# A change to a kernel

A Trainium2 kernel in raw Bass. Each change is traced through the code before it is run; then its result is given, and at the end why.

## The inputs

From the reference program:

~~~python
kernel_name = 'mk_flamingo_gated_d4_seqx_r8_5fb62d'
~~~

The reference program's inputs, by name, type and shape:

~~~text
x: float32 [4, 256, 256]
itok_BxS_13_99985: int32 [4, 256]
ctx_2048: float32 [4, 256, 256]
mask_Bx1xSxS_fk0: float32 [4, 1, 256, 256]
g_xattn: float32 [4]
g_ffn: float32 [4]
L0_ffn_gate_w: float32 [32, 256]
L0_ffn_Wg: float32 [32, 256, 96]
L0_ffn_Wu: float32 [32, 256, 96]
L0_ffn_Wd: float32 [32, 96, 256]
L0_ffn_cWg: float32 [16, 256, 128]
L0_ffn_cWu: float32 [16, 256, 128]
L0_ffn_cWd: float32 [16, 128, 256]
L1_xattn_Wq: float32 [256, 256]
L1_xattn_bq: float32 [256]
L1_xattn_Wkv: float32 [256, 512]
L1_xattn_bkv: float32 [512]
L1_xattn_Wp: float32 [256, 256]
L1_xattn_bp: float32 [256]
L1_ffn_gate_weight: float32 [128, 256]
L1_ffn_gate_up_proj: float32 [48, 192, 256]
L1_ffn_down_proj: float32 [48, 256, 96]
L1_ffn_old_to_new: int32 [128]
L2_xattn_Wq: float32 [256, 256]
L2_xattn_Wk: float32 [256, 256]
L2_xattn_Wv: float32 [256, 256]
L2_xattn_Wo: float32 [256, 256]
L2_xattn_gate: float32 [1, 32, 1, 1]
L2_ffn_gate_w: float32 [2, 256]
L2_ffn_w_gate: float32 [2, 1024, 256]
L2_ffn_w_up: float32 [2, 1024, 256]
L2_ffn_w_down: float32 [2, 256, 1024]
L3_ffn_w_gate: float32 [256, 8]
L3_ffn_w_gate_up: float32 [8, 256, 256]
L3_ffn_w_down: float32 [8, 128, 256]
L3_ffn_w_sh_gate_up: float32 [256, 1024]
L3_ffn_w_sh_down: float32 [512, 256]
~~~

## The kernel

This version passes the check below. Parts that the changes do not touch are left out, as marked.

~~~python
from contextlib import ExitStack
import numpy as np
import concourse.bass as bass
from concourse import mybir
F32 = mybir.dt.float32
F16 = mybir.dt.float16
I16 = mybir.dt.int16
I32 = mybir.dt.int32
ALU = mybir.AluOpType
ACT = mybir.ActivationFunctionType
AX = mybir.AxisListType
RMAX = bass.bass_isa.ReduceOp.max
P = 128
D = 256
KT = D // P
B, S = 4, 256
T = B * S
NT = T // P
HALF = 512
LAYERS = 8
FFN = {0: (0, 8), 1: (8, 40), 5: (48, 16), 7: (64, 12)}
BLOCKS = 76
SELECTED = [1]
SEL_BLOCKS = max(FFN[l][1] for l in SELECTED)
# ... lines 25 to 31 left out
ROUTER = {1: (0, 32, 4), 3: (32, 128, 8), 5: (160, 2, 1), 7: (162, 8, 2)}
ROUTER_COLS = 170
KEPT = 48
CAP = 96
INTER3 = 96
QUAD = 4
QUADS = KEPT // QUAD
CHUNKS = QUAD * CAP // P
QS = QUAD * CAP
# ... lines 41 to 45 left out
XS = 16.0
WS = 64.0
CS = 256.0
HS = 16.0
GS = 256.0
KS = 64.0
XW = 1.0 / (XS * WS)
CW = 1.0 / (CS * WS)
# ... lines 54 to 56 left out
BIG = 3.0e38
# ... lines 58 to 87 left out
def build(nc, w_blocks, w_experts, w_router, w_attn, x_in, ctxt, tok_ids, mask, g_all, l2_bias_rows, l2_bias_v,
          l4_gate, o2n_col, o2n_row, k_sel, k_rope, k_ident, k_ident16, k_tri, k_iota, k_slot, k_pick, out):
    ctx = ExitStack()
    with ctx:
        def sb(name, shape, dt=F32):
            return ctx.enter_context(nc.sbuf_tensor(name, shape, dt))
        def sem(name):
            return ctx.enter_context(nc.semaphore(name))
        s2_all = ctx.enter_context(nc.psum_tensor("s2_all", [P, 6, 512], F32))
        bank = [s2_all[:, i, :] for i in range(6)]
        s2 = [s2_all[:, 2 * i:2 * i + 2, :].rearrange("p a k -> p (a k)") for i in range(S2_BUFS)]
        bank += [ctx.enter_context(nc.psum_tensor(f"bank{i}", [P, 512], F32)) for i in range(6, 8)]
        bank16 = [b[:, :].bitcast(F16) for b in bank]
# ... lines 101 to 105 left out
        c_hi = sb("c_hi", [P, KT, T], F16)
        c_lo = sb("c_lo", [P, KT, T], F16)
# ... lines 108 to 114 left out
        sel = sb("sel", [P, SEL_BLOCKS * P], F16)
# ... lines 116 to 123 left out
        ident16 = sb("ident16", [P, P], F16)
        zeros16 = sb("zeros16", [P, HALF], F16)
# ... lines 126 to 135 left out
        scratch = sb("scratch", [P, 3])
        weights = sb("weights", [P, NT, 64])
        wsplit = sb("wsplit", [P, NT, P], F16)
# ... lines 139 to 141 left out
        small = sb("small", [P, 8, P])
        region = sb("region", [P, 6 * NT * D])
        R = NT * D
# ... lines 145 to 147 left out
        LGW = P + 8
        logits = region[:, 0:NT * LGW].rearrange("p (t e) -> p t e", t=NT)
        replaced = region[:, NT * LGW:2 * NT * LGW].rearrange("p (t e) -> p t e", t=NT)
        expo = region[:, 2 * NT * LGW:2 * NT * LGW + NT * P].rearrange("p (t e) -> p t e", t=NT)
        o = 2 * NT * LGW + NT * P
        old3 = region[:, o:o + NT * 3 * P // 2].bitcast(F16).rearrange("p (a t e) -> p a t e", a=3, t=NT)
        o += NT * 3 * P // 2
        old3t = region[:, o:o + 3 * T // 2].bitcast(F16).rearrange("p (a t) -> p a t", a=3)
# ... lines 156 to 162 stand in the diff
        o2n_f = region[:, o + 3 * P + 1:o + 3 * P + 2]
        iota = region[:, o + 3 * P + 2:o + 3 * P + 2 + KEPT]
        o += 3 * P + 2 + KEPT
# ... lines 166 to 173 stand in the diff
        xq6 = region[:, 3 * R:3 * R + R // 2].bitcast(F16).rearrange("p (t d) -> p t d", t=NT)
        cq6 = region[:, 3 * R + R // 2:4 * R].bitcast(F16).rearrange("p (k t) -> p k t", k=KT)
        qn = region[:, 0:R].rearrange("p (t d) -> p t d", t=NT)
        kn = region[:, R:2 * R].rearrange("p (t d) -> p t d", t=NT)
        akn = region[:, 4 * R:5 * R].rearrange("p (t d) -> p t d", t=NT)
# ... lines 179 to 185 stand in the diff
        bias_v = sb("bias_v", [P, KT])
        rope = sb("rope", [P, 2, 2, L4_DIM])
        gate4 = sb("gate4", [P, L4_HEADS])
        ag = sb("ag", [P, 16 * T], F16)
# ... lines 190 to 217 left out
        scale_g = [small[:, 6, s * 64:(s + 1) * 64].rearrange("p (a t h) -> p a t h", a=2, t=NT)
                   for s in range(2)]
        slot_no = sb("slot_no", [P, CAP])
        pick3 = sb("pick3", [P, CHUNKS, 2])
        w_slot = sb("w_slot", [P, 2, CHUNKS])
# ... lines 223 to 229 stand in the diff
              for b in range(2)]
        silu3 = [ffbuf[0:INTER3, b * QS:(b + 1) * QS] for b in range(2)]
        hid3 = [ffbuf[0:INTER3, (2 + b) * QS:(3 + b) * QS] for b in range(2)]
        y16 = [ffbuf[:, 4 * QS + b * CHUNKS * D:4 * QS + (b + 1) * CHUNKS * D].bitcast(F16)
               .rearrange("p (a c d) -> p a c d", a=2, c=CHUNKS) for b in range(2)]
# ... lines 235 to 276 left out
        m_old = sem("m_old")
        m_oldt = sem("m_oldt")
        m_oldc = sem("m_oldc")
        m_new = sem("m_new")
        m_pick = sem("m_pick")
# ... lines 282 to 286 left out
        a2_vt = sem("a2_vt")
# ... lines 288 to 296 left out
        a4_c = sem("a4_c")
        a4_ce = sem("a4_ce")
        a4_ready = sem("a4_ready")
        a4_mask = sem("a4_mask")
        a4_gate = sem("a4_gate")
# ... lines 302 to 324 left out
        a4_aexp = sem("a4_aexp")
        a4_alo = sem("a4_alo")
# ... lines 327 to 333 stand in the diff
        s3_hot = sem("s3_hot")
        s3_hot_t = [sem(f"s3_hot_t{b}") for b in range(2)]
# ... lines 336 to 338 left out
        s3_ws = sem("s3_ws")
# ... lines 340 to 349 left out
        we_land = [sem(f"we_land{j}") for j in range(QUAD)]
# ... lines 351 to 381 left out
        def resident_part(n):
            name, k, c = resident[n]
            src, hi, lo, scale = {"c": (ctxf, c_hi, c_lo, CS), "aw": (awf, aw_hi, aw_lo, WS),
# ... lines 385 to 387 left out
        def _(sp):
# ... lines 389 to 420 left out
            def turn_heads4(g, kind):
                s = g % 2
                src, dst = staging[kind][s], turned[s][kind]
# ... lines 424 to 489 left out
        def _(pool):
# ... lines 491 to 556 left out
            def attention4():
# ... lines 558 to 585 left out
                def adapter_values():
# ... lines 587 to 594 left out
                    part = w[:, :, 0:last].rearrange("p k (h d) -> p k h d", d=L4_DIM)
# ... lines 596 to 614 left out
                def adapter_maximum(m):
# ... lines 616 to 618 left out
                    src = small[:, 0, c:c + 8].rearrange("p (t h) -> p t h", t=2).unsqueeze(3)
# ... lines 620 to 630 left out
                ones = L4_DIM
# ... lines 632 to 688 left out
        def _(pe):
# ... lines 690 to 708 left out
            def router(l):
                c0, ne, _ = ROUTER[l]
                for i in range(NT):
                    pairs = [(*x_tile(i)[k], rw_hi[:, k, c0:c0 + ne], rw_lo[:, k, c0:c0 + ne]) for k in range(KT)]
                    m = mm3(bank[(6 if l in EXPERTS else 4) + i // 4][:, (i % 4) * P:(i % 4) * P + ne], pairs)
                m.then_inc(s_logit, 1)
            def transpose_weights(l):
                f = SELECTED.index(l)
                pe.wait_ge(s_ws, f + 1)
# ... lines 718 to 737 stand in the diff
                    c = slice(i * KEPT, (i + 1) * KEPT)
                    for j in range(i + 1):
# ... lines 740 to 745 stand in the diff
                def gate_up(it, k, fresh):
                    s, h = k // 2, k % 2
# ... lines 748 to 758 left out
                def combine(it, k):
# ... lines 760 to 763 left out
                    nc.tensor.matmul(bank[2 * h + 2 - PRODUCTS[l]][:, :], w, cwt[:, h * HALF:(h + 1) * HALF],
                                     start=True, stop=True, skip_group_check=True).then_inc(s_cw, 1)
# ... lines 766 to 777 left out
                pe.wait_ge(s_sel, 16 * (SELECTED.index(l) + 1))
                pe.wait_ge(s_cwt, SELECTED.index(l) + 1)
                for b in range(4, 8):
                    nc.tensor.matmul(bank[b][:, :], zeros16[:, 0:P], zeros16[:, :], start=True, stop=True,
                                     skip_group_check=True)
# ... lines 783 to 796 left out
                    with pe.Fori(it0 + 1, it1 - 1) as it:
                        iteration(it, False, False)
# ... lines 799 to 815 stand in the diff
                            pe.wait_ge(s3_gl, 2 * (q - 1) + k + 1)
                        if k == 0:
                            pe.wait_ge(s3_hot, CHUNKS * (q + 1))
                        for i in range(NT):
# ... lines 820 to 832 stand in the diff
                    if q:
                        pe.wait_ge(s3_yl, CHUNKS * q)
                        pe.wait_ge(we_lo, QUAD * q)
                    else:
                        pe.wait_ge(we_first, QUAD)
# ... lines 838 to 863 left out
                def chunk_ready(q, c):
                    pe.wait_ge(s3_yl, CHUNKS * q + c + 1)
                    pe.wait_ge(s3_hot_t[q % 2], 16 * CHUNKS * (q // 2 + 1))
# ... lines 867 to 872 left out
                def combine_last(q):
                    for c in range(CHUNKS):
                        chunk_ready(q, c)
                    for h in range(2):
                        for i in range(4 * h, 4 * h + 4):
                            for c in range(CHUNKS):
                                m = add_tile(q, c, i)
                        m.then_inc(s3_half, 1)
# ... lines 881 to 890 stand in the diff
                combine_last(QUADS - 1)
            def ffn_out(l):
# ... lines 893 to 932 left out
            def c_tile(i):
                return [(c_hi[:, k, i * P:(i + 1) * P], c_lo[:, k, i * P:(i + 1) * P]) for k in range(KT)]
            def project(tile, bank0, name, done, copied=None):
                w0 = AW_COLS[name]
                for i in range(NT):
                    if copied is not None and i % 2 == 0:
                        pe.wait_ge(copied, i // 2 + 1)
                    pairs = [(*tile(i)[k], aw_hi[:, k, w0:w0 + D], aw_lo[:, k, w0:w0 + D]) for k in range(KT)]
                    m = mm3(bank[bank0 + i // 2][:, (i % 2) * D:(i % 2 + 1) * D], pairs)
                    if i % 2:
                        m.then_inc(done, 1)
# ... lines 944 to 953 left out
            def context2():
                project(c_tile, 0, "l2k", a2_k)
                w0 = AW_COLS["l2v"]
                for b in range(4):
                    c, h = b // 2, b % 2
                    pairs = [(aw_hi[:, k, w0 + c * P:w0 + (c + 1) * P], aw_lo[:, k, w0 + c * P:w0 + (c + 1) * P],
                              c_hi[:, k, h * HALF:(h + 1) * HALF], c_lo[:, k, h * HALF:(h + 1) * HALF])
                             for k in range(KT)]
                    pe.wait_ge(a2_ke, b + 1)
                    m = mm3(bank[b][:, :], pairs)
# ... lines 964 to 970 stand in the diff
                project(x_tile, 0, "l2q", a2_q)
                pe.wait_ge(a2_vi, 1)
# ... lines 973 to 1026 left out
            def attention4():
                project(x_tile, 4, "l4k", a4_p)
# ... lines 1029 to 1090 left out
                def adapter_values(k, parts):
# ... lines 1092 to 1099 left out
                    for qt in parts:
# ... lines 1101 to 1103 left out
                        if whole(k):
                            for kt in range(2):
                                w = kt * S + qt * P
                                mm = nc.tensor.matmul(o, pa_t[n_whole(k) % PA_BUFS][:, w:w + P],
                                                      av_w[:, 2 * b + kt, vw], start=(kt == 0), stop=(kt == 1),
                                                      skip_group_check=True)
# ... lines 1110 to 1132 left out
            def fp8_gemm():
                for h in range(2):
# ... lines 1135 to 1142 left out
                    for i in range(4 * h, 4 * h + 4):
                        b = i // 2
                        for k in range(KT):
                            m = nc.tensor.matmul(bank[i][:, k * D:(k + 1) * D], xt_hi[:, k, i * P:(i + 1) * P],
                                                 cq6[:, k, b * D:(b + 1) * D], start=True, stop=True,
                                                 skip_group_check=True)
# ... lines 1149 to 1151 left out
            for l in range(NLAYERS):
# ... lines 1153 to 1156 left out
                if l in SELECTED or l == 3:
                    router(l)
# ... lines 1159 to 1168 stand in the diff
                    attention2()
                if l == 4:
# ... lines 1171 to 1174 left out
        def _(act):
# ... lines 1176 to 1178 left out
            def transpose_xn(l):
                n = XT_ORDER.index(l)
                for b in range(4):
                    act.wait_ge(xt_ps, 4 * n + b + 1)
                    nc.scalar.activation(xt_hi[:, b // 2, (b % 2) * HALF:(b % 2 + 1) * HALF], bank[b][:, :],
                                         ACT.Copy, scale=XS).then_inc(xt_h, 1)
            def router(l):
                n = list(ROUTER).index(l)
                ne = ROUTER[l][1]
                act.wait_ge(s_rexp_in, n + 1)
                nc.scalar.activation(expo[:, :, 0:ne], expo[:, :, 0:ne], ACT.Exp).then_inc(s_rexp, 1)
            def ffn(l):
# ... lines 1191 to 1193 left out
                def gate(it, k, fresh):
# ... lines 1195 to 1198 left out
                    nc.scalar.activation(silu[:, h, :], bank[2 * h][:, :], ACT.Silu, scale=XW).then_inc(s_silu, 1)
# ... lines 1200 to 1216 left out
            def ffn_out(l):
# ... lines 1218 to 1225 left out
                def hidden(n):
# ... lines 1227 to 1230 left out
                    nc.scalar.activation(hid_hi[:, h, :], hid[:, h, :], ACT.Copy).then_inc(s_hh, 1)
# ... lines 1232 to 1234 left out
                for n in range(halves):
# ... lines 1236 to 1240 left out
                    if l == 0 and n < UNITS:
                        if n == 0:
                            act.wait_ge(s_const, 16 * LOADS)
                        src, hi, lo, scale = resident_part(n)
                        nc.scalar.activation(hi, src, ACT.Copy, scale=scale).then_inc(s_setup_act, 1)
            def tokens3():
                act.wait_ge(ln_xn, 4 * NT)
                nc.scalar.activation(x16[0], xn[:, :, :], ACT.Copy, scale=XS).then_inc(s3_xh, 1)
            def experts3():
                def gather_high(q):
                    for k in range(KT):
# ... lines 1252 to 1254 left out
                        nc.scalar.activation(xe[q % 2][:, 0, k, :], bank[2 + k][:, 0:QS], ACT.Copy).then_inc(s3_gh, 1)
                def weights_high(q):
                    for e in range(QUAD * q, QUAD * (q + 1)):
                        act.wait_ge(we_land[e % QUAD], 16 * (q + 1))
                        if q > 1:
                            act.wait_ge(s3_y, CHUNKS * (q - 1))
# ... lines 1261 to 1266 stand in the diff
                        act.wait_ge(s3_hid, q - 1)
                    nc.scalar.activation(silu3[q % 2], bank[0][0:INTER3, 0:QS], ACT.Silu, scale=XW).then_inc(s3_silu, 1)
                    act.wait_ge(s3_hid, q + 1)
                    if q > 1:
                        act.wait_ge(s3_y, CHUNKS * (q - 1))
                    nc.scalar.activation(hid_hi[0:INTER3, q % 2, 0:QS], hid3[q % 2], ACT.Copy).then_inc(s3_hh, 1)
# ... lines 1273 to 1275 left out
                    for c in range(CHUNKS):
                        act.wait_ge(s3_y, CHUNKS * q + (2, 3, 3)[c])
                        act.wait_ge(s3_ws, q + 1)
                        if c == 2:
                            act.wait_ge(s3_yl, CHUNKS * q + 1)
                        if q > 1:
                            act.wait_ge(s3_c, q - 1)
                        nc.scalar.activation(y16[q % 2][:, 0, c, :], bank[c % 2][:, (c // 2) * D:(c // 2 + 1) * D], ACT.Copy,
                                             scale=w_slot[:, q % 2, c:c + 1]).then_inc(s3_yh, 1)
            def output_projection(l):
                for b in range(4):
                    act.wait_ge(G[l, "ot"], b + 1)
# ... lines 1288 to 1298 stand in the diff
                    nc.scalar.activation(kraw[:, 2 * b:2 * b + 2, :].rearrange("p t d -> p (t d)"), bank[b][:, :],
                                         ACT.Copy, scale=CW).then_inc(a2_ke, 1)
                for b in range(4):
                    act.wait_ge(a2_v, b + 1)
                    c, h = b // 2, b % 2
                    nc.scalar.activation(vt[:, c, h * HALF:(h + 1) * HALF], bank[b][:, :], ACT.Identity,
                                         bias=bias_v[:, c:c + 1], scale=CW).then_inc(a2_vt, 1)
            def attention2():
# ... lines 1307 to 1311 left out
                def copy_group(g, s, n):
                    act.wait_ge(G[2, "tp"], g * 2 + (n + 1))
                    nc.scalar.activation(turned[s][n], bank16[7], ACT.Copy).then_inc(G[2, "te"], 1)
                for n in range(2):
                    copy_group(0, 0, n)
                for n in range(L2_ALL):
# ... lines 1318 to 1322 left out
                    nc.scalar.activation(p2[n % P2_BUFS], s2[n % S2_BUFS], ACT.Exp,
                                         bias=small[:, 1, s * L2_UNITS + v:s * L2_UNITS + v + 1],
                                         scale=scale_g[s][:, 0, i, h:h + 1],
# ... lines 1326 to 1330 left out
            def attention4():
# ... lines 1332 to 1370 left out
                for n in range(L4_ALL + ADAPTER_LAG):
# ... lines 1372 to 1383 left out
                    if n < L4_ALL and act_casts(n):
# ... lines 1385 to 1387 left out
                        nc.scalar.activation(p4_hl[n % HL_BUFS][:, 0:HALF], p4[n % P4_BUFS].rearrange("p h k -> p (h k)"),
                                             ACT.Copy).then_inc(a4_hia, 1)
# ... lines 1390 to 1400 left out
            def selector_load(l):
                first, blocks = FFN[l]
                act.dma_start(sel[:, 0:blocks * P], k_sel[:, first * P:(first + blocks) * P]).then_inc(s_sel, 16)
            for l in range(NLAYERS):
                norm(l)
                if l == 0:
                    act.wait_ge(s_first, 16 * FIRST_LOADS)
                    nc.scalar.activation(g_tanh[:, :], g_raw[:, :], ACT.Tanh).then_inc(s_setup_act, 1)
                if l in SELECTED:
                    selector_load(l)
                if l == 3:
# ... lines 1412 to 1415 left out
                    act.dma_start(tri, k_tri).then_inc(s_map, 16)
                    act.dma_start(slot_no[:, :], k_slot.partition_broadcast(P)).then_inc(s_map, 16)
                    act.dma_start(pick3[:, :, :], k_pick).then_inc(s_map, 16)
# ... lines 1419 to 1440 stand in the diff
                    attention2()
                if l == 4:
# ... lines 1443 to 1446 left out
        def _(dve):
            n_own = [0]
            def link(ins):
                n_own[0] += 1
                ins.then_inc(s_v, 1)
                dve.wait_ge(s_v, n_own[0])
# ... lines 1453 to 1457 left out
            def norm(l):
# ... lines 1459 to 1463 left out
                for i in range(NT):
                    nc.vector.tensor_scalar(xn[:, i, :], x[:, i, :], moments[:, i, 0:1], rstd[:, i:i + 1],
                                            ALU.subtract, ALU.mult).then_inc(ln_xn, 1)
# ... lines 1467 to 1488 left out
            def router(l, part):
                n = list(ROUTER).index(l)
                _, ne, top = ROUTER[l]
                pad = max(ne, 8)
# ... lines 1493 to 1498 stand in the diff
                        link(nc.vector.memset(logits[:, :, ne:pad], -BIG))
# ... lines 1500 to 1533 stand in the diff
                    for i in range(NT):
                        m = nc.vector.match_replace(replaced[:, i, 0:pad + 8], top8[:, i, :], logits[:, i, 0:pad + 8],
                                                    -BIG / 2)
                    link(m)
                    link(nc.vector.tensor_tensor(replaced[:, :, 0:ne], replaced[:, :, 0:ne], logits[:, :, 0:ne],
                                                 ALU.not_equal))
                if part == 3:
# ... lines 1541 to 1547 stand in the diff
                    link(nc.vector.tensor_scalar(inv, inv, g_ffn[:, l:l + 1] if l in EXPERTS else GS, None, ALU.mult))
                    dst = expo[:, :, 0:ne] if l == 3 else weights[:, :, 0:ne]
                    link(nc.vector.tensor_tensor(dst, expo[:, :, 0:ne], inv.unsqueeze(2).broadcast_to([P, NT, ne]),
                                                 ALU.mult))
                if part == 3 and l == 1:
# ... lines 1553 to 1585 stand in the diff
                    for e in range(2):
                        ins = nc.vector.tensor_tensor(w_slot[:, q % 2, :], w_slot[:, q % 2, :], w_pair[:, :, e], ALU.add)
                        if e == 0:
                            link(ins)
                    ins.then_inc(s3_ws, 1)
                def weights_low(q):
                    for e in range(QUAD * q, QUAD * (q + 1)):
                        hi, lo = expert_weights(e)
                        dve.wait_ge(we_hi, e - QUAD + 1)
                        nc.vector.scalar_tensor_tensor(out=lo, in0=w_in[:, e % QUAD, 0:EW], scalar=WS, in1=hi, op0=ALU.mult,
                                                       op1=ALU.subtract).then_inc(we_lo, 1)
                def one_hot(q):
                    if q > 1:
                        dve.wait_ge(s3_g, 2 * (q - 1))
                        dve.wait_ge(s3_hot_t[q % 2], 16 * CHUNKS * (q // 2))
                    for c in range(CHUNKS):
                        split_at = CAP - 32 * c
                        for e, s0, s1, n0 in ((c, 0, split_at, 32 * c), (c + 1, split_at, P, 0)):
                            n = s1 - s0
                            m = nc.vector.tensor_tensor(
                                hot[q % 2][:, c, :, s0:s1],
                                key3[:, :, QUAD * q + e:QUAD * q + e + 1].broadcast_to([P, NT, n]),
# ... lines 1608 to 1619 stand in the diff
                    nc.vector.scalar_tensor_tensor(out=hid3[q % 2], in0=bank[1][0:INTER3, 0:QS], scalar=XW * HS,
                                                   in1=silu3[q % 2], op0=ALU.mult, op1=ALU.mult).then_inc(s3_hid, 1)
                    dve.wait_ge(s3_hh, q + 1)
                    nc.vector.tensor_tensor(hid_lo[0:INTER3, q % 2, 0:QS], hid3[q % 2], hid_hi[0:INTER3, q % 2, 0:QS],
                                            ALU.subtract).then_inc(s3_hl, 1)
# ... lines 1625 to 1627 left out
                    for c in range(CHUNKS):
                        dve.wait_ge(s3_yh, CHUNKS * q + c + 1)
                        nc.vector.scalar_tensor_tensor(out=y16[q % 2][:, 1, c, :], in0=bank[c % 2][:, (c // 2) * D:(c // 2 + 1) * D],
                                                       scalar=w_slot[:, q % 2, c:c + 1], in1=y16[q % 2][:, 0, c, :],
                                                       op0=ALU.mult, op1=ALU.subtract).then_inc(s3_yl, 1)
# ... lines 1633 to 1678 left out
            def ffn_out(l):
# ... lines 1680 to 1708 left out
                def low_part(n):
                    src, hi, lo, scale = resident_part(n)
# ... lines 1711 to 2003 left out
            nc.vector.memset(small[:, :, :], 0.0).then_inc(s_setup, 1)
# ... lines 2005 to 2007 left out
            for l in range(NLAYERS):
                norm(l)
                if l in XT_ORDER:
# ... lines 2011 to 2021 stand in the diff
                if l in EXPERTS:
                    ffn_out(l)
# ... lines 2024 to 2029 left out
            nc.vector.memset(small[:, 7, 0:1], 0.0).then_inc(ln_var, LAYERS + 1 - NLAYERS)
NLAYERS = 8
RUN_BLOCKS = max(f + n for l, (f, n) in FFN.items() if l < NLAYERS)
def selector():
    sel = np.zeros((P, BLOCKS * P), np.float16)
    def put(l, rows):
        c = FFN[l][0] * P + np.arange(len(rows))
        sel[rows, c] = 1.0
# ... lines 2038 to 2050 left out
def kernel(**inputs):
# ... lines 2052 to 2061 left out
        return np.concatenate([cols(gate), down if up is None else cols(up), down], axis=2)
# ... lines 2063 to 2089 left out
    arrays = {
# ... lines 2091 to 2103 left out
        "o2n_row": a["L1_ffn_old_to_new"].reshape(P),
        "k_sel": selector(),
# ... lines 2106 to 2112 stand in the diff
    }
    nc = _bacc.Bacc("TRN2", target_bir_lowering=False, num_devices=1)
# ... lines 2115 to 2124 left out
~~~

## The check

Each version is built for the chip and then run in the instruction-level simulator with its race detector on. The run must end, and the outputs must be finite and agree with the reference within bounds. A version can fail by a data race, a semaphore race, a deadlock, NaN or inf, wrong values, a read of memory that it has not written, or a refusal by the build. The simulator fills memory that was never written with NaN and refuses most reads of bytes that still belong to an earlier tile. The race detector takes semaphore waits and drains, with what follows from them, as order. Queue order serves between TensorE's matmuls and transposes, except in the row-tile case below; on another engine it does not order a compute instruction's write after an earlier compute instruction's read, whatever the distance. It also counts as data races, when nothing orders them, two engines on one PSUM bank and 32-partition quadrant, reads included; two matmuls from different row tiles of one tiling mode into one bank and quadrant; and two Pool instructions in which different Q7 cores both read or both write the same 16 partitions, the cores being counted from each operand's start partition. A wait on an engine's compute instruction covers its earlier compute instructions. Most reads of SBUF or PSUM bytes last written under another tensor's name are refused, padding included.

## Change 1, to the kernel above

~~~diff
--- before.py
+++ after.py
@@ -156,7 +156,6 @@
         o += 3 * T // 2
         picks = region[:, o:o + NT * KEPT // 2].bitcast(F16).rearrange("p (t e) -> p t e", t=NT)
         o += NT * KEPT // 2
-        keep = region[:, o:o + P]
         drop = region[:, o + P:o + 2 * P]
         o2n_r = region[:, o + 2 * P:o + 3 * P].bitcast(I32)
         o2n_c = region[:, o + 3 * P:o + 3 * P + 1].bitcast(I32)
@@ -166,8 +165,6 @@
         o2n_map = region[:, o:o + KEPT // 2].bitcast(F16)
         o += KEPT // 2
         tri = region[:, o:o + P].bitcast(F16)
-        o += P
-        new_w = region[:, o:o + NT * KEPT].rearrange("p (t e) -> p t e", t=NT)
         q6 = region[:, 0:R]
         e6 = region[:, R:2 * R]
         ctx6 = region[:, 2 * R:3 * R]
@@ -179,7 +176,7 @@
         avn = region[:, 5 * R:6 * R].rearrange("p (t d) -> p t d", t=NT)
         tmp = region[:, 3 * R:4 * R].rearrange("p (t d) -> p t d", t=NT)
         vint = region[:, 3 * R:3 * R + R // 2].bitcast(F16).rearrange("p (k t) -> p k t", k=KT)
-        v16 = region[:, 4 * R:4 * R + R // 2].bitcast(F16).rearrange("p (t d) -> p t d", t=NT)
+        v16 = region[:, 2 * R:2 * R + R // 2].bitcast(F16).rearrange("p (t d) -> p t d", t=NT)
         on = xn
         cmax = sb("cmax", [P, 2, 16])
         bias_rows = sb("bias_rows", [P, 3, D])
@@ -223,7 +220,7 @@
         w_pair = sb("w_pair", [P, CHUNKS, 2])
         g3 = sb("g3", [P, 1])
         key3 = cwt[:, 0:2 * NT * KEPT].bitcast(F32).rearrange("p (t e) -> p t e", t=NT)
-        x16 = [c[:, :, :].rearrange("p k t -> p (k t)").rearrange("p (t d) -> p t d", t=NT) for c in (c_hi, c_lo)]
+        x16 = [sel[:, a * NT * D:(a + 1) * NT * D].rearrange("p (t d) -> p t d", t=NT) for a in range(2)]
         hot = [ag[:, 3 * b * T:3 * (b + 1) * T].rearrange("p (c t s) -> p c t s", c=CHUNKS, t=NT) for b in range(2)]
         hot_t = [ag[:, (6 + 3 * b) * T:(9 + 3 * b) * T].rearrange("p (c t) -> p c t", c=CHUNKS) for b in range(2)]
         xe = [ag[:, 12 * T + 4 * b * QS:12 * T + 4 * (b + 1) * QS].rearrange("p (a k s) -> p a k s", a=2, k=KT)
@@ -327,7 +324,6 @@
         a4_ahi = sem("a4_ahi")
         a4_apv = sem("a4_apv")
         p2_turned = [sem(f"p2_turned{j}") for j in range(P2_BUFS)]
-        s3_key = sem("s3_key")
         s3_w = sem("s3_w")
         s3_xh = sem("s3_xh")
         s3_x = sem("s3_x")
@@ -718,20 +714,18 @@
                 for i in range(NT):
                     m = nc.tensor.transpose(bank16[6][:, i * P:(i + 1) * P], wsplit[:, i, :], ident16[:, :])
                 m.then_inc(s_cwt_ps, 1)
-            def turn_experts():
-                pe.wait_ge(m_old, 1)
-                for a in range(3):
-                    for i in range(NT):
-                        m = nc.tensor.transpose(bank16[4 + a][:, i * P:(i + 1) * P], old3[:, a, i, :], ident16[:, :])
-                m.then_inc(m_oldt, 1)
-            def map_experts():
-                pe.wait_ge(m_oldc, 1)
-                for i in range(NT):
-                    t = slice(i * P, (i + 1) * P)
-                    c = slice(i * KEPT, (i + 1) * KEPT)
-                    nc.tensor.matmul(bank[7][:, c], old3t[:, 0, t], o2n_map, start=True, stop=False)
-                    nc.tensor.matmul(bank[7][:, c], old3t[:, 1, t], o2n_map, start=False, stop=True)
-                    m = nc.tensor.matmul(bank[4][:, c], old3t[:, 2, t], o2n_map, start=True, stop=True)
+            def turn_picks():
+                for h in range(2):
+                    pe.wait_ge(m_old, h + 1)
+                    for i in range(4 * h, 4 * h + 4):
+                        m = nc.tensor.transpose(bank16[6][:, i * P:(i + 1) * P], old3[:, 2, i, :], ident16[:, :])
+                    m.then_inc(m_oldt, 1)
+            def count_picks():
+                for h in range(2):
+                    pe.wait_ge(m_oldc, h + 1)
+                    for i in range(4 * h, 4 * h + 4):
+                        m = nc.tensor.matmul(bank[7][:, i * KEPT:(i + 1) * KEPT], old3t[:, 2, i * P:(i + 1) * P], o2n_map,
+                                             start=True, stop=True)
                 m.then_inc(m_new, 1)
                 pe.wait_ge(m_pick, 1)
                 for i in range(NT):
@@ -740,6 +734,20 @@
                         m = nc.tensor.matmul(bank[5][:, c], tri[:, 0:P] if j == i else tri[:, P:2 * P],
                                              picks[:, j, :], start=(j == 0), stop=(j == i))
                 m.then_inc(m_cum, 1)
+            def turn_weights():
+                pe.wait_ge(m_old, 3)
+                for a in range(2):
+                    for i in range(NT):
+                        m = nc.tensor.transpose(bank16[4 + 2 * a][:, i * P:(i + 1) * P], old3[:, a, i, :], ident16[:, :])
+                m.then_inc(m_oldt, 1)
+            def map_weights():
+                pe.wait_ge(m_oldc, 3)
+                for i in range(NT):
+                    t = slice(i * P, (i + 1) * P)
+                    c = slice(i * KEPT, (i + 1) * KEPT)
+                    nc.tensor.matmul(bank[7][:, c], old3t[:, 0, t], o2n_map, start=True, stop=False)
+                    m = nc.tensor.matmul(bank[7][:, c], old3t[:, 1, t], o2n_map, start=False, stop=True)
+                m.then_inc(m_new, 1)
             def ffn(l):
                 first, blocks = FFN[l]
                 it0, it1 = first // RING, (first + blocks) // RING
@@ -799,17 +807,21 @@
                 iteration(it1 - 1, False, True)
                 down(it1 - 1, UNITS - 1)
             def experts3():
-                turn_experts()
-                map_experts()
-                pe.wait_ge(s3_key, 1)
-                for b in range(4, 8):
-                    nc.tensor.matmul(bank[b][:, :], zeros16[:, 0:P], zeros16[:, :], start=True, stop=True,
-                                     skip_group_check=True)
+                turn_picks()
+                count_picks()
                 pe.wait_ge(s3_x, 1)
-                pe.wait_ge(s3_w, 1)
+                def slot_weights(q):
+                    for c in range(CHUNKS):
+                        e = QUAD * q + c
+                        o = QS + 4 * CHUNKS * (q % 2) + 4 * c
+                        for i in range(NT):
+                            w = wsplit[:, i, :].rearrange("p (a e) -> p a e", a=2)[:, :, e:e + 2]
+                            m = nc.tensor.matmul(bank[2][:, o:o + 4], hot[q % 2][:, c, i, :], w,
+                                                 start=False, stop=(i == NT - 1), skip_group_check=True)
+                    return m
                 def gather(q):
                     v = hot[q % 2]
-                    if q:
+                    if q > 1:
                         pe.wait_ge(s3_ws, q)
                     for k in range(KT):
                         if q:
@@ -820,13 +832,11 @@
                             for a in range(2):
                                 m = nc.tensor.matmul(bank[2 + k][:, 0:QS], x16[a][:, i, k * P:(k + 1) * P], v[:, :, i, :],
                                                      start=(i + a == 0), stop=(i + a == NT), skip_group_check=True)
-                        if k == 0:
-                            for c in range(CHUNKS):
-                                e = QUAD * q + c
-                                for i in range(NT):
-                                    w = wsplit[:, i, :].rearrange("p (a e) -> p a e", a=2)[:, :, e:e + 2]
-                                    m = nc.tensor.matmul(bank[2][:, QS + 4 * c:QS + 4 * c + 4], v[:, c, i, :], w,
-                                                         start=False, stop=(i == NT - 1), skip_group_check=True)
+                        if k == 0 and q:
+                            if q == 1:
+                                pe.wait_ge(s3_w, 1)
+                                slot_weights(0)
+                            m = slot_weights(q)
                         m.then_inc(s3_g, 1)
                 def gate_up(q):
                     pe.wait_ge(s3_gl, 2 * q + 2)
@@ -881,10 +891,17 @@
                     nc.tensor.matmul(bank[0][:, 0:1], zeros16[:, 0:P], zeros16[:, 0:1], start=True, stop=True,
                                      skip_group_check=True).then_inc(s3_c, 1)
                 gather(0)
+                turn_weights()
                 for q in range(QUADS):
                     gate_up(q)
+                    if q == 0:
+                        map_weights()
                     if q + 1 < QUADS:
                         gather(q + 1)
+                    if q == 0:
+                        for b in range(4, 8):
+                            nc.tensor.matmul(bank[b][:, :], zeros16[:, 0:P], zeros16[:, :], start=True, stop=True,
+                                             skip_group_check=True)
                     down(q)
                     if q:
                         combine(q - 1)
@@ -964,7 +981,7 @@
                     m.then_inc(a2_v, 1)
                 pe.wait_ge(a2_vt, 4)
             def context4():
-                project(c_tile, 0, "l4k", a4_c)
+                project(c_tile, 0, "l4k", a4_c, copied=a2_vt)
                 project(c_tile, 0, "l4v", a4_c, copied=a4_ce)
                 pe.wait_ge(a4_ce, 8)
             def attention2():
@@ -1159,10 +1176,10 @@
                 if l == 1:
                     context2()
                 if l == 3:
-                    context4()
                     experts3()
                 if l in SELECTED:
                     ffn(l)
+                    context4()
                 if l in EXPERTS:
                     ffn_out(l)
                 if l == 2:
@@ -1261,6 +1278,10 @@
                         nc.scalar.activation(expert_weights(e)[0], w_in[:, e % QUAD, 0:EW], ACT.Copy, scale=WS
                                              ).then_inc(we_hi, 1)
                 gather_high(0)
+                act.wait_ge(m_oldt, 3)
+                for a in range(2):
+                    m = nc.scalar.activation(old3t[:, a, :], bank16[4 + 2 * a], ACT.Copy)
+                m.then_inc(m_oldc, 1)
                 for q in range(QUADS):
                     act.wait_ge(s3_u, q + 1)
                     if q > 1:
@@ -1288,11 +1309,12 @@
                     k, c = b // 2, slice((b % 2) * HALF, (b % 2 + 1) * HALF)
                     nc.scalar.activation(xt_hi[:, k, c], bank[b][:, :], ACT.Identity,
                                          scale=small[:, 3, 64 + k:65 + k] if l == 2 else CS).then_inc(G[l, "oh"], 1)
-            def context4(n):
-                for b in range(4):
-                    act.wait_ge(a4_c, 4 * n + b + 1)
-                    nc.scalar.activation((akn, avn)[n][:, 2 * b:2 * b + 2, :].rearrange("p t d -> p (t d)"), bank[b][:, :],
-                                         ACT.Copy, scale=CW * (KS, 1.0)[n]).then_inc(a4_ce, 1)
+            def context4():
+                for n in range(2):
+                    for b in range(4):
+                        act.wait_ge(a4_c, 4 * n + b + 1)
+                        nc.scalar.activation((akn, avn)[n][:, 2 * b:2 * b + 2, :].rearrange("p t d -> p (t d)"), bank[b][:, :],
+                                             ACT.Copy, scale=CW * (KS, 1.0)[n]).then_inc(a4_ce, 1)
             def context2():
                 for b in range(4):
                     act.wait_ge(a2_k, b + 1)
@@ -1419,22 +1441,21 @@
                 if l in XT_ORDER:
                     transpose_xn(l)
                 if l == 3:
-                    nc.scalar.activation(gate4[:, :], gate4[:, :], ACT.Tanh).then_inc(a4_gate, 1)
-                    context4(0)
+                    tokens3()
+                    for h in range(2):
+                        act.wait_ge(m_oldt, h + 1)
+                        c = slice(h * HALF, (h + 1) * HALF)
+                        nc.scalar.activation(old3t[:, 2, c], bank16[6][:, c], ACT.Copy).then_inc(m_oldc, 1)
                 if l in SELECTED or l == 3:
                     router(l)
                 if l == 1:
                     context2()
                 if l == 3:
-                    context4(1)
-                    tokens3()
-                    act.wait_ge(m_oldt, 1)
-                    for a in range(3):
-                        m = nc.scalar.activation(old3t[:, a, :], bank16[4 + a], ACT.Copy)
-                    m.then_inc(m_oldc, 1)
                     experts3()
+                    nc.scalar.activation(gate4[:, :], gate4[:, :], ACT.Tanh).then_inc(a4_gate, 1)
                 if l in SELECTED:
                     ffn(l)
+                    context4()
                 if l in EXPERTS:
                     ffn_out(l)
                 if l == 2:
@@ -1493,6 +1514,15 @@
                 b0 = 6 if l in EXPERTS else 4
                 top8 = small[:, 0, 0:64].rearrange("p (t e) -> p t e", t=NT)
                 total, inv = small[:, 1, 0:NT], small[:, 2, 0:NT]
+                def picks_old():
+                    for h in range(2):
+                        t = slice(4 * h, 4 * h + 4)
+                        for i in range(4 * h, 4 * h + 4):
+                            m = nc.vector.match_replace(replaced[:, i, 0:pad + 8], top8[:, i, :], logits[:, i, 0:pad + 8],
+                                                        -BIG / 2)
+                        link(m)
+                        nc.vector.tensor_tensor(old3[:, 2, t, :], replaced[:, t, 0:ne], logits[:, t, 0:ne],
+                                                ALU.not_equal).then_inc(m_old, 1)
                 if part == 0:
                     link(nc.vector.memset(logits[:, :, pad:pad + 8], BIG))
                     if pad > ne:
@@ -1500,34 +1530,33 @@
                 if part == 0 and l == 3:
                     dve.wait_ge(s_map, 16 * 6)
                     link(nc.vector.tensor_copy(drop, o2n_r))
-                    link(nc.vector.tensor_scalar(keep, drop, -1.0, None, ALU.not_equal))
-                    link(nc.vector.tensor_scalar(drop, keep, -1.0, BIG, ALU.add, ALU.mult))
+                    link(nc.vector.tensor_scalar(drop, drop, -1.0, -BIG, ALU.is_equal, ALU.mult))
                     link(nc.vector.tensor_copy(o2n_f, o2n_c))
                     link(nc.vector.tensor_scalar(o2n_map, iota, o2n_f, None, ALU.is_equal))
                 if part == 1:
                     dve.wait_ge(s_logit, n + 1)
                     for b in range(2):
-                        m = nc.vector.tensor_scalar(logits[:, 4 * b:4 * b + 4, 0:ne],
-                                                    bank[b0 + b][:, :].rearrange("p (t e) -> p t e", t=4)[:, :, 0:ne],
-                                                    XW, None, ALU.mult)
+                        src = bank[b0 + b][:, :].rearrange("p (t e) -> p t e", t=4)[:, :, 0:ne]
+                        if l == 3:
+                            m = nc.vector.scalar_tensor_tensor(out=logits[:, 4 * b:4 * b + 4, 0:ne], in0=src, scalar=XW,
+                                                               in1=drop.unsqueeze(1).broadcast_to([P, 4, ne]),
+                                                               op0=ALU.mult, op1=ALU.add)
+                        else:
+                            m = nc.vector.tensor_scalar(logits[:, 4 * b:4 * b + 4, 0:ne], src, XW, None, ALU.mult)
                     link(m)
                     if l in EXPERTS:
                         nc.vector.memset(scratch[:, 0:1], 0.0).then_inc(s_lgr, 1)
-                if part == 1 and l == 3:
-                    for i in range(NT):
-                        m = nc.vector.tensor_tensor(logits[:, i, 0:ne], logits[:, i, 0:ne], keep, ALU.mult)
-                    link(m)
-                    for i in range(NT):
-                        m = nc.vector.tensor_tensor(logits[:, i, 0:ne], logits[:, i, 0:ne], drop, ALU.add)
-                    link(m)
                 if part == 1:
                     for i in range(NT):
                         m = nc.vector.max(top8[:, i, :], logits[:, i, 0:pad])
                     link(m)
+                if part == (2 if l == 3 else 1):
+                    if l == 3:
+                        picks_old()
                     nc.vector.tensor_tensor(expo[:, :, 0:ne], logits[:, :, 0:ne],
                                             top8[:, :, 0:1].broadcast_to([P, NT, ne]), ALU.subtract
                                             ).then_inc(s_rexp_in, 1)
-                if part == 2:
+                if part == 2 and l != 3:
                     dve.wait_ge(s_rexp_in, n + 1)
                     if top < 8:
                         link(nc.vector.memset(top8[:, :, top:8], BIG))
@@ -1541,7 +1570,11 @@
                     dve.wait_ge(s_rexp, n + 1)
                     if l == 5:
                         link(nc.vector.tensor_reduce(total, expo[:, :, 0:ne], AX.X, ALU.add))
-                    link(nc.vector.tensor_tensor(expo[:, :, 0:ne], expo[:, :, 0:ne], replaced[:, :, 0:ne], ALU.mult))
+                    if l == 3:
+                        dve.wait_ge(m_old, 2)
+                        link(nc.vector.tensor_tensor(expo[:, :, :], expo[:, :, :], old3[:, 2, :, :], ALU.mult))
+                    else:
+                        link(nc.vector.tensor_tensor(expo[:, :, 0:ne], expo[:, :, 0:ne], replaced[:, :, 0:ne], ALU.mult))
                     if l != 5:
                         link(nc.vector.tensor_reduce(total, expo[:, :, 0:ne], AX.X, ALU.add))
                     link(nc.vector.reciprocal(inv, total))
@@ -1553,33 +1586,35 @@
                     pair = weights[:, :, 0:32].rearrange("p t (c g) -> p t c g", g=2)
                     link(nc.vector.tensor_tensor(weights[:, :, 32:48], pair[:, :, :, 0], pair[:, :, :, 1], ALU.add))
                     link(nc.vector.tensor_scalar(weights[:, :, 32:48], weights[:, :, 32:48], SMALL, None, ALU.mult))
-            def map_experts():
-                link(nc.vector.tensor_copy(old3[:, 0, :, :], expo[:, :, :]))
-                nc.vector.tensor_tensor(old3[:, 1, :, :], expo[:, :, :], old3[:, 0, :, :], ALU.subtract)
-                link(nc.vector.tensor_copy(old3[:, 2, :, :], replaced[:, :, 0:P]))
-                nc.vector.memset(small[:, 7, 0:1], 0.0).then_inc(m_old, 1)
+            def tokens3():
                 nc.vector.tensor_scalar(g3[:, :], g_tanh[:, 3:4], 1.0 / YS, None, ALU.mult)
                 dve.wait_ge(s3_xh, 1)
                 nc.vector.scalar_tensor_tensor(out=x16[1], in0=xn[:, :, :], scalar=XS, in1=x16[0], op0=ALU.mult,
                                                op1=ALU.subtract).then_inc(s3_x, 1)
+            def count_keys():
                 dve.wait_ge(m_new, 1)
-                nc.vector.tensor_copy(picks, bank[4][:, 0:NT * KEPT].rearrange("p (t e) -> p t e", t=NT)).then_inc(m_pick, 1)
-                link(nc.vector.tensor_copy(new_w, bank[7][:, 0:NT * KEPT].rearrange("p (t e) -> p t e", t=NT)))
+                new = bank[7][:, 0:NT * KEPT].rearrange("p (t e) -> p t e", t=NT)
+                nc.vector.tensor_copy(picks, new).then_inc(m_pick, 1)
+                link(nc.vector.tensor_scalar(key3, new, 1.0, None, ALU.min))
                 dve.wait_ge(m_cum, 1)
-                dve.wait_ge(m_pick, 1)
-                link(nc.vector.tensor_tensor(key3, picks, bank[5][:, 0:NT * KEPT].rearrange("p (t e) -> p t e", t=NT),
-                                             ALU.mult))
-                nc.vector.memset(scratch[:, 0:1], 0.0).then_inc(s3_key, 1)
+                link(nc.vector.scalar_tensor_tensor(out=key3, in0=bank[5][:, 0:NT * KEPT].rearrange("p (t e) -> p t e", t=NT),
+                                                    scalar=1.0, in1=key3, op0=ALU.add, op1=ALU.mult))
+            def new_weights():
+                link(nc.vector.tensor_copy(old3[:, 0, :, :], expo[:, :, :]))
+                nc.vector.tensor_tensor(old3[:, 1, :, :], expo[:, :, :], old3[:, 0, :, :], ALU.subtract).then_inc(m_old, 1)
             def experts3():
                 def gather_low(q):
                     for k in range(KT):
                         dve.wait_ge(s3_gh, 2 * q + k + 1)
                         nc.vector.tensor_tensor(xe[q % 2][:, 1, k, :], bank[2 + k][:, 0:QS], xe[q % 2][:, 0, k, :],
                                                 ALU.subtract).then_inc(s3_gl, 1)
-                        if k == 0:
+                        if k == 0 and q:
+                            if q == 1:
+                                slot_weights(0)
                             slot_weights(q)
                 def slot_weights(q):
-                    w = bank[2][:, QS:QS + 4 * CHUNKS].rearrange("p (c a e) -> p c a e", c=CHUNKS, a=2)
+                    o = QS + 4 * CHUNKS * (q % 2)
+                    w = bank[2][:, o:o + 4 * CHUNKS].rearrange("p (c a e) -> p c a e", c=CHUNKS, a=2)
                     link(nc.vector.tensor_tensor(w_pair[:, :, :], w[:, :, 0, :], pick3[:, :, :], ALU.mult))
                     link(nc.vector.tensor_reduce(w_slot[:, q % 2, :], w_pair[:, :, :], AX.X, ALU.add))
                     link(nc.vector.tensor_tensor(w_pair[:, :, :], w[:, :, 1, :], pick3[:, :, :], ALU.mult))
@@ -1608,12 +1643,17 @@
                                 slot_no[:, n0:n0 + n].unsqueeze(1).broadcast_to([P, NT, n]), ALU.is_equal)
                         m.then_inc(s3_hot, 1)
                 one_hot(0)
-                link(nc.vector.tensor_copy(wsplit[:, :, 0:KEPT], new_w))
-                nc.vector.tensor_tensor(wsplit[:, :, 64:64 + KEPT], new_w, wsplit[:, :, 0:KEPT],
-                                        ALU.subtract).then_inc(s3_w, 1)
+                router(3, 3)
+                new_weights()
+                gather_low(0)
                 one_hot(1)
-                gather_low(0)
                 for q in range(QUADS):
+                    if q == 0:
+                        dve.wait_ge(m_new, 2)
+                        new_w = bank[7][:, 0:NT * KEPT].rearrange("p (t e) -> p t e", t=NT)
+                        link(nc.vector.tensor_copy(wsplit[:, :, 0:KEPT], new_w))
+                        nc.vector.tensor_tensor(wsplit[:, :, 64:64 + KEPT], new_w, wsplit[:, :, 0:KEPT],
+                                                ALU.subtract).then_inc(s3_w, 1)
                     dve.wait_ge(s3_silu, q + 1)
                     if q > 1:
                         dve.wait_ge(s3_hh, q - 1)
@@ -2011,11 +2051,14 @@
                     transpose_xn(l)
                 if l in ROUTER:
                     router(l, 0)
-                if l in SELECTED or l == 3:
+                if l in SELECTED:
                     for part in (1, 2, 3):
                         router(l, part)
                 if l == 3:
-                    map_experts()
+                    tokens3()
+                    for part in (1, 2):
+                        router(l, part)
+                    count_keys()
                     experts3()
                 if l in SELECTED:
                     ffn(l)
@@ -2106,7 +2149,7 @@
         "k_rope": rope_tables(),
         "k_ident": np.eye(P, dtype=np.float32),
         "k_ident16": np.eye(P, dtype=np.float16),
-        "k_tri": np.concatenate([np.triu(np.ones((P, P))), np.ones((P, P))], axis=1).astype(np.float16),
+        "k_tri": np.concatenate([np.triu(np.ones((P, P)), 1), np.ones((P, P))], axis=1).astype(np.float16),
         "k_iota": np.arange(KEPT, dtype=np.float32),
         "k_slot": np.arange(1, CAP + 1, dtype=np.float32),
         "k_pick": slot_experts(),
~~~

### Trace

1. The diff, in order.
- Region views: `keep` and `new_w` removed; `v16` moves from 4R to 2R.
- `x16` moves from `c_hi`/`c_lo` to `sel`; `s3_key` is removed.
- PE: `turn_experts`/`map_experts` become `turn_picks` (bank 6), `count_picks` (banks 7, 5), `turn_weights` (banks 4, 6) and `map_weights` (bank 7). The semaphores are m_old, m_oldt, m_oldc, m_new, m_pick and m_cum.
- PE `experts3`: slot weights for q=0 are delayed into gather(1), at bank 2 columns QS+12*(q%2). The clearing of banks 4-7 moves after gather(1).
- `context4` moves from layer 3 to layer 1, after `ffn`, on PE and ACT (banks 0-3, akn, avn). The gate4 tanh moves later.
- ACT: `tokens3` comes first; two half-bank copies of old3t[2] are added, and the a=0,1 copies move into `experts3`.
- DVE: `picks_old`, a fused drop bias, `count_keys`, `new_weights`, and a new order of parts.
- k_tri becomes strictly upper triangular.

2. Region sizes. R = 8*256 = 2048. The logits end at 8*136 = 1088, replaced at 2176, expo at 3200, old3 at 4736, old3t at 6272, picks at 6464. The block of 3*128+2+48 = 434 ends at 6898, o2n_map at 6922 and tri at 7050. Does layer 3 overwrite akn, which is now filled in layer 1? akn starts at 4R = 8192, so layer 3's printed views stay below it. `v16` leaves 4R for 4096..5120. The locations of kraw and vt are on left-out lines, so their overlap with akn or v16 cannot be judged.

3. `sel` holds 40*128 = 5120 fp16 columns, and x16 needs 2*8*256 = 4096. ACT writes x16[0] after `ln_xn` of layer 3, far behind layer 1's selector reads. DVE writes x16[1] after s3_xh, and PE waits `s3_x`. The readers use the same tensor name, so this closes.

4. `context4` on PE after ffn(1): are banks 0-3 free? The last `down` needs hidden values that ACT and DVE form from those banks. `copied=a2_vt` asks for at most 4, already reached. The second projection asks a4_ce for 1..4, and the final wait is 8. ACT gives 4 for n=0 and 4 for n=1. Banks 4-7, which hold the layer output, are untouched, so the printed lines close it.

5. DVE values. `drop` becomes (drop == -1) * -BIG, then logits = bank*XW + drop. A dropped expert gets about -3e38, as intended before. With the strict triangle, key = min(new,1)*(count before + 1), which equals the old inclusive count for 0/1 picks. With values of 2 the stated counts would differ, but `picks` previously multiplied directly and distinct mapping implies 0/1. No fault follows here.

6. First half of `turn_picks`. DVE runs match_replace for i=0..3, links, then `tensor_tensor(old3[:, 2, t, :], ...).then_inc(m_old, 1)`: m_old = 1. DVE had already read bank 6 with a link in layer 2's output projection, and the logits use banks 4 and 5, so PE may take bank 6. PE runs `pe.wait_ge(m_old, 1)`, transposes i=0..3 to bank16[6] columns 0..511, and m_oldt becomes 1.

7. Second half. DVE proceeds to i=4..7 with no wait on ACT, and m_old = 2. PE runs `pe.wait_ge(m_old, h + 1)` with h=1, that is 2, and transposes i=4..7 into bank16[6] columns 512..1023. What does ACT do meanwhile? At `act.wait_ge(m_oldt, h + 1)` with h=0 it passes at 1 and runs `nc.scalar.activation(old3t[:, 2, c], bank16[6][:, c], ACT.Copy)` on columns 0..511, then m_oldc = 1.

8. Are those halves in separate banks? One bank is 2 KiB, which is 1024 fp16 columns. Columns 0..511 are bytes 0..1023 and columns 512..1023 are bytes 1024..2047 of the same bank 6, on all 128 partitions. The Trainium skill's page "PSUM — Partial Sum Buffer" states that a TensorE write and a ScalarE read of one bank and quadrant collide even at disjoint columns.

9. Does anything order ACT's h=0 read before PE's h=1 writes? PE's only waits between them are on m_old. PE first waits m_oldc in `count_picks`, after all eight transposes. DVE's path to m_old = 2 is match_replace, link (s_v) and tensor_tensor; neither m_oldc nor an ACT increment is waited on there. The other direction is open too: ACT asks m_oldt for 1, not 2. The pair is unordered in both directions. The old code had a single m_oldt after every transpose, so it had no such overlap.

10. Remaining waits, for a deadlock. ACT: tokens3, two m_oldt waits, router exp, gather_high(0), m_oldt ≥ 3. DVE: count_keys waits m_new 1 (after m_oldc 2), gives m_pick, takes m_cum, then one_hot(0), router part 3 (s_rexp 2), m_old = 3, gather_low(0). PE: gather(0), turn_weights, gate_up(0), map_weights (m_oldc 3), m_new = 2, gather(1) with s3_w. Each link has an earlier supplier, and no cycle shows.

11. Bank 2 slot weights in gather(1): the start=True matmul clears the bits, then start=False matmuls write columns 384..395 for q=0 and 396..407 for q=1, below 512. Bank 7 in `count_picks`: DVE waits m_new, given after all eight matmuls. Banks 4 and 6 in `turn_weights`: ACT reads after m_oldt 3, when both are complete. The clearing of banks 4-7 after gather(1) follows s3_w, which comes after DVE's reads of bank 7. These close.

12. Weighing: the bank 6 overlap between PE's second-half transposes and ACT's first-half copy has no ordering edge, so a happens-before detector should report it whatever the timing. The left-out kraw/vt positions remain a lesser uncertainty in layers 1 and 2. The forecast is a data race by PSUM bank conflict.

Verdict before the run: it fails with a data race (chance of passing: 5 in 100).

### Result

The version failed with a data race.

~~~text
PsumBankConflict: PSUM bank conflict (core 0): PE WRITE(bank6) and the earlier Activation READ(bank6) both use PSUM bank 6, partitions 0-31, and nothing orders them: the earlier instruction is Activation instruction #390 and engine PE is only synchronized with Activation instructions through #389.
Prior Instruction I-14961 : ACT Activation wait:S[m_oldt]>=1 out=[dt.float16@region_set+11520:[[24576, 128], [1, 512]]] in=[dt.float16@bank6_set:[[1024, 128], [1, 512]], 0, 1, 0] func=ActivationFunctionType.Copy  update:S[m_oldc]++1
Current Instruction I-5793 :  PE Matmult wait:S[m_old]>=2 out=[dt.float16@bank6_set+512:[[1024, 128], [1, 128]]] in=[dt.float16@ident16_set:[[128, 128], [1, 128]], dt.float16@region_set+8960:[[24576, 128], [1, 128]]] start_tensor_calc=True stop_tensor_calc=True is_transpose=True tile_size=(128, 128) tile_position=(0, 0) 
~~~

## Trying a fix

Steps 6 to 9 found this fault. Activation #390, waiting `m_oldt`>=1, reads bank 6 columns 0 to 511; the PE transpose waiting `m_old`>=2 writes that bank from column 512. The halves need separate banks: bank 4 is free until `turn_weights` and preserves their overlap.

~~~diff
--- before.py
+++ after.py
@@ -719,5 +719,5 @@
                     pe.wait_ge(m_old, h + 1)
                     for i in range(4 * h, 4 * h + 4):
-                        m = nc.tensor.transpose(bank16[6][:, i * P:(i + 1) * P], old3[:, 2, i, :], ident16[:, :])
+                        m = nc.tensor.transpose(bank16[6 - 2 * h][:, i * P:(i + 1) * P], old3[:, 2, i, :], ident16[:, :])
                     m.then_inc(m_oldt, 1)
             def count_picks():
@@ -1446,5 +1446,5 @@
                         act.wait_ge(m_oldt, h + 1)
                         c = slice(h * HALF, (h + 1) * HALF)
-                        nc.scalar.activation(old3t[:, 2, c], bank16[6][:, c], ACT.Copy).then_inc(m_oldc, 1)
+                        nc.scalar.activation(old3t[:, 2, c], bank16[6 - 2 * h][:, c], ACT.Copy).then_inc(m_oldc, 1)
                 if l in SELECTED or l == 3:
                     router(l)
~~~

ACT now reads bank 6 while PE writes bank 4, then reads bank 4 after `m_oldt`>=2. `count_picks` takes `m_oldc`>=2 before `turn_weights` reuses both banks, and its own writes use 7 and 5. No count or storage grows. Earlier use of bank 4 should be closed by the layer's normalisation and router waits. The larger risk is a hidden fault from the moved `v16` or from `context4` in layer 1, whose neighbours are partly left out. Chance of passing: 75 in 100.

The patched version failed with a data race.

~~~text
RaceCondition: Single-core race (core 0)
WRITE(w_pair) without proper synchronization with prior op READ(w_pair) which is DVE instruction #860, but this WRITE is only synchronized with DVE instructions through #859.
Prior Instruction I-18388 : DVE TensorTensor wait:S[s_v]>=73 out=[dt.float32@w_slot_set:[[6, 128], [1, 3]]] in=[dt.float32@w_slot_set:[[6, 128], [1, 3]], dt.float32@w_pair_set+1:[[6, 128], [2, 3]]] op=AluOpType.add  update:S[s3_ws]++1
Current Instruction I-18389 : DVE TensorTensor out=[dt.float32@w_pair_set:[[6, 128], [1, 6]]] in=[dt.float32@s2_all_set+1420:[[3072, 128], [4, 3], [1, 2]], dt.float32@pick3_set:[[6, 128], [1, 6]]] op=AluOpType.mult  update:S[s_v]++1
~~~

### A second try, on top of the first

The first fault is gone and another that it hid now shows. DVE #860 ends `slot_weights(0)`: its `ALU.add` reads `w_pair` from offset 1 and raises only `s3_ws`. The next instruction opens `slot_weights(1)`, because input offset 1420 is bank 2 at 1024, plus `QS` = 384 and 12. It overwrites `w_pair`, knowing DVE only through #859, the link to `s_v`>=73. The change's `slot_weights(0)` inside `gather_low(1)` put the two calls next to each other; formerly one call stood in each `gather_low`, with other waits between. A repair can order #860 before that write. A DVE wait for `s3_ws`>=1 between the calls does so, reuses the existing increment, and places the second increment after the wait. Later calls remain one per `gather_low`.

~~~diff
--- before.py
+++ after.py
@@ -1612,4 +1612,5 @@
                             if q == 1:
                                 slot_weights(0)
+                                dve.wait_ge(s3_ws, 1)
                             slot_weights(q)
                 def slot_weights(q):
~~~

The wait follows the instruction that raises `s3_ws` to 1, so it cannot deadlock, and it covers the last read of `w_pair` before its overwrite. ACT still receives 1 for quad 0 and 2 for quad 1, and `gather(2)` still waits for 2. The remaining risk is a third hidden fault: the cleared banks after `gather(1)`, the later `gate4` activation, or the relocated adapter data read in layer 4. Parts of those paths are left out. Chance of passing: 77 in 100.

The patched version passed the check.

The pass confirms both repairs together: the runs showed each race gone in turn, though the wait on `s3_ws` was never tested without the bank change. It also bears out that the moved views and `context4` hide no further fault in the simulator; the patched version was not run on a chip. The first try's claim that bank 4 was free of earlier use rested on left-out lines, and this pass supports it. The patch cures the faults, keeps both half handoffs and gives up only the back-to-back start of the second `slot_weights`.

## Why change 1 failed

The Trainium skill's PSUM page decides the first fault: two engines may not touch one bank and 32-partition quadrant at once, reads and disjoint columns included. Before the change, one `m_oldt` increment after all the transposes kept PE and ACT apart.

The check's rule decides the second: on DVE, queue order does not order a write after an earlier read. Before the change each `gather_low` made one `slot_weights` call, and PE's `gather(q)` waited for `s3_ws` from q = 1 on, before the gather whose high copy DVE awaits through `s3_gh`; ACT's wait between the two is on left-out lines. The change makes that wait `if q > 1` and calls `slot_weights(0)` directly before `slot_weights(1)`, so nothing stands between them.

A chip can be harmed by the first: if the two accesses overlap, the skill gives PSUM_COLLISION, status 1004 and wrong data for the colliding read. Whether they overlap in time was not run. For the second, the runs give only the check's verdict: nothing printed shows that a chip would let the later write overtake the earlier read on DVE, so the added wait may do no more than satisfy the check.

The trace in hindsight. The forecast was right. Steps 7 to 9 decided it, and recounted they hold: `old3t[2]` starts at 4736 + 1024 = 5760 floats, which is fp16 offset 11520.

The trace missed a hazard that the first try's run showed. Steps 10 and 11 follow the waits and the banks of the slot weights, yet no step looks at `w_pair`, which the second `slot_weights` writes directly after the first reads it.

Step 5's "distinct mapping implies 0/1" is a guess, because the map's data are not printed. Step 4 leans on left-out `ffn` lines, and step 6 on the left-out `EXPERTS` for banks 4 and 5. Step 2 left the places of kraw and vt open.

The patched version keeps that layout, the strict triangle and the moved `context4`, so those doubts gave no failure in the simulator.

To carry over. When one PSUM handoff is split into halves so that a second engine can start early, check whether both halves lie in one 2 KiB bank and touch a common 32-partition quadrant. If they do, look for a wait that orders the reader's first half against the writer's second. When a helper is called twice in a row, check also that the first call's last read of a shared buffer is ordered before the second call's first write to it.
